# A change to a kernel

A Trainium2 kernel in raw Bass. Each change is traced through the code before it is run; then its result is given, and at the end why.

## The inputs

From the reference program:

~~~python
kernel_name = 'mk_dlrm_tower_d1_rec_r8_a4b44a'
~~~

The reference program's inputs, by name, type and shape:

~~~text
dense_ctx: float32 [512, 16]
ids: int32 [512, 32]
tbl_0: float32 [1000, 16]
tbl_1: float32 [12500, 16]
tbl_2: float32 [1250, 16]
tbl_3: float32 [12500, 16]
tbl_4: float32 [12500, 16]
tbl_5: float32 [1000, 16]
tbl_6: float32 [1250, 16]
tbl_7: float32 [1000, 16]
tbl_8: float32 [125000, 16]
tbl_9: float32 [125000, 16]
tbl_10: float32 [12500, 16]
tbl_11: float32 [12500, 16]
tbl_12: float32 [125000, 16]
tbl_13: float32 [1250, 16]
tbl_14: float32 [1250, 16]
tbl_15: float32 [12500, 16]
tbl_16: float32 [125000, 16]
tbl_17: float32 [1250, 16]
tbl_18: float32 [12500, 16]
tbl_19: float32 [12500, 16]
tbl_20: float32 [1250, 16]
tbl_21: float32 [1250, 16]
tbl_22: float32 [1000, 16]
tbl_23: float32 [1000, 16]
tbl_24: float32 [1250, 16]
tbl_25: float32 [12500, 16]
tbl_26: float32 [1000, 16]
tbl_27: float32 [1250, 16]
tbl_28: float32 [125000, 16]
tbl_29: float32 [1000, 16]
tbl_30: float32 [1000, 16]
tbl_31: float32 [12500, 16]
W_top1: float32 [272, 512]
b_top1: float32 [512]
W_top2: float32 [512, 256]
b_top2: float32 [256]
W_top3: float32 [256, 1]
L0_rec_W0: float32 [128, 1024]
L0_rec_b0: float32 [128]
L0_rec_W1: float32 [128, 2048]
L0_rec_b1: float32 [128]
L0_rec_W2: float32 [128, 2048]
L0_rec_b2: float32 [128]
~~~

## The kernel

This version passes the check below.

~~~python
from contextlib import ExitStack
import concourse.bass as bass
from concourse import mybir
F32 = mybir.dt.float32
F32R = mybir.dt.float32r
I32 = mybir.dt.int32
ALU = mybir.AluOpType
ACT = mybir.ActivationFunctionType
AX_X = mybir.AxisListType.X
P = 128
FIELDS = 32
EMB = 16
HALF = 64
COLS = 512
SAMPLES = COLS // EMB
QUARTER = P // FIELDS
LOOKUPS = SAMPLES // QUARTER
PAIR_TILES = FIELDS // 2 // QUARTER
ROWS = FIELDS + FIELDS // 2
REST = 3 * FIELDS
CROSS_TILES = FIELDS * HALF // P
UNIT = 2
UNITS = CROSS_TILES // UNIT
UNITS0 = PAIR_TILES // UNIT
KINDS = "PSPSPSPP"
SPLIT_UNITS = [k for k in range(UNITS) if KINDS[k] != "P"]
PLAIN_UNITS = [k for k in range(UNITS) if KINDS[k] == "P"]
SPLITS = len(SPLIT_UNITS)
PLAINS = len(PLAIN_UNITS)
PLAIN_RING = 4
WHOLE_RING = 3
PSUM_RING = 2
SPLIT_RING = 5
LAG = 2
LOW_LAG = 3
XREP_PARTS = 2
def kind_of(layer, c, k, chunks):
    if layer == 2 and c == chunks - 1 and KINDS[k] == "D":
        return "S"
    return KINDS[k]
def cin_tower(nc, ids, table, w0a, w0b, w0_rest, w1, w2, biases, dense,
              top1, top1_bias, top2, top2_bias, top3, out):
    chunks = ids.shape[1] // LOOKUPS - 1
    batch = chunks * SAMPLES
    hidden1 = top1.shape[1]
    hidden2 = top2.shape[2]
    tiles1 = hidden1 // P
    tiles2 = hidden2 // P
    assert chunks >= 4 and batch <= COLS
    assert tiles1 == 2 * PSUM_RING and tiles2 <= 2
    x0_dram = nc.dram_tensor("x0_rows", (chunks, ROWS, COLS), F32, kind="Internal").ap()
    plain_no, split_no, whole_no, psum_no = {}, {}, {}, {}
    def number_layer0(c):
        for k in range(UNITS0):
            plain_no[0, c, k] = len(plain_no)
    def number_cross(layer, c):
        for k in range(UNITS):
            kind = kind_of(layer, c, k, chunks)
            if kind == "P":
                plain_no[layer, c, k] = len(plain_no)
            else:
                split_no[layer, c, k] = len(split_no)
                numbers = whole_no if kind == "S" else psum_no
                numbers[layer, c, k] = len(numbers)
    number_layer0(0)
    for c in range(chunks):
        number_cross(1, c)
        if c + 1 < chunks:
            number_layer0(c + 1)
        number_cross(2, c)
    plains_to = {(2, c): plain_no[2, c, PLAIN_UNITS[-1]] + 1 for c in range(chunks)}
    splits_to = {(i, c): split_no[i, c, SPLIT_UNITS[-1]] + 1 for i in (1, 2) for c in range(chunks)}
    with ExitStack() as ctx:
        def sb(name, shape, dt=F32):
            return ctx.enter_context(nc.sbuf_tensor(name, shape, dt))
        def ps(name, cols):
            return ctx.enter_context(nc.psum_tensor(name, [P, cols], F32))
        def sem(name):
            return ctx.enter_context(nc.semaphore(name))
        idx_local = sb("idx_local", [P, (chunks + 1) * LOOKUPS], I32)
        idx = sb("idx", [P, chunks, LOOKUPS], I32)
        gathered = sb("gathered", [P, 2, LOOKUPS * EMB])
        rot = sb("rot", [P, PAIR_TILES + 1, COLS])
        rest_rot = sb("rest_rot", [FIELDS, 2, COLS])
        xrep = sb("xrep", [P, 2, CROSS_TILES, COLS])
        z_plain = sb("z_plain", [P, PLAIN_RING, UNIT, COLS])
        z_whole = sb("z_whole", [P, WHOLE_RING, UNIT, COLS])
        z_high = sb("z_high", [P, SPLIT_RING, UNIT, COLS], F32R)
        z_low = sb("z_low", [P, SPLIT_RING, UNIT, COLS], F32R)
        rest_whole = sb("rest_whole", [FIELDS, COLS])
        rest_parts = sb("rest_parts", [REST, COLS], F32R)
        kept01 = sb("kept01", [P, 2, COLS])
        kept2 = sb("kept2", [P, COLS])
        w0_sb = sb("w0_sb", [P, PAIR_TILES, P])
        w0b_sb = sb("w0b_sb", [P, PAIR_TILES, P])
        w_plain = [None] + [sb(f"w{i}_plain", [P, PLAINS, UNIT, P]) for i in (1, 2)]
        w_low = [None] + [sb(f"w{i}_low", [P, SPLITS, UNIT, P], F32R) for i in (1, 2)]
        w_high = [None] + [sb(f"w{i}_high", [P, SPLITS, UNIT, P], F32R) for i in (1, 2)]
        w_rest = sb("w_rest", [REST, P])
        w_rest_parts = sb("w_rest_parts", [REST, P], F32R)
        bias_sb = sb("bias_sb", [P, 3])
        sums01 = sb("sums01", [P, batch])
        sums2 = sb("sums2", [P, batch])
        top1_bias_sb = sb("top1_bias_sb", [P, tiles1])
        top2_bias_sb = sb("top2_bias_sb", [P, tiles2])
        top3_sb = sb("top3_sb", [P, tiles2])
        out_sb = sb("out_sb", [1, batch])
        dense_sb = sb("dense_sb", [EMB, batch])
        top1d_sb = sb("top1d_sb", [EMB, hidden1])
        staging = z_whole[:].rearrange("p r u n -> p (r u n)")[:, 0:2 * SPLITS * UNIT * P]
        staging = staging.rearrange("p (l j t n) -> p l j t n", l=2, j=SPLITS, t=UNIT)
        w_whole = [None, staging[:, 0], staging[:, 1]]
        spare = xrep[:, 0, :, :].rearrange("p j n -> p (j n)")
        top1_sb = spare[:, 0:2 * hidden1].rearrange("p (t n) -> p t n", t=2)
        top2_sb = spare[:, 2 * hidden1:2 * hidden1 + tiles1 * hidden2].rearrange("p (t n) -> p t n", t=tiles1)
        hid1 = z_plain[:].rearrange("p r u n -> p (r u) n")[:, 0:tiles1, 0:batch]
        hid2 = z_plain[:].rearrange("p r u n -> p (r u) n")[:, tiles1:tiles1 + tiles2, 0:batch]
        y = [ps("y0", COLS), ps("y1", COLS)]
        h = [ps("h0", COLS), ps("h1", COLS)]
        z_psum = ps("z_psum", PSUM_RING * UNIT * COLS)[:].rearrange("p (r u n) -> p r u n", r=PSUM_RING, u=UNIT)
        mlp = [z_psum[:, t // UNIT, t % UNIT, :] for t in range(tiles1)]
        def y_of(layer, c):
            if layer == 0:
                group = 3 * c - 1 if c else 0
            elif layer == 1:
                group = 3 * c + 1
            else:
                group = 3 * c + 3 if c + 1 < chunks else 3 * c + 2
            return y[group % 2]
        ids_loaded = sem("ids_loaded")
        w0_loaded = sem("w0_loaded")
        w_loaded = [None, sem("w1_loaded"), sem("w2_loaded")]
        bias_loaded = sem("bias_loaded")
        dense_loaded = sem("dense_loaded")
        top_loaded = sem("top_loaded")
        idx_ready = sem("idx_ready")
        rows_gathered = [sem("rows_gathered_a"), sem("rows_gathered_b")]
        x0_stored = [sem("x0_stored_a"), sem("x0_stored_b")]
        rest_loaded = sem("rest_loaded")
        rot_loaded = [sem(f"rot_loaded{k}") for k in range(UNITS0)]
        xrep_loaded = [[sem(f"xrep_loaded_{'ab'[u]}{q}") for q in range(XREP_PARTS)] for u in range(2)]
        w0_folded = sem("w0_folded")
        w_high_ready = sem("w_high_ready")
        w_low_ready = sem("w_low_ready")
        plain_made = sem("plain_made")
        plain_used = sem("plain_used")
        split_made = sem("split_made")
        high_made = sem("high_made")
        low_made_pool = sem("low_made_pool")
        low_made_dve = sem("low_made_dve")
        split_used = sem("split_used")
        rest_made = sem("rest_made")
        rest_high = sem("rest_high")
        rest_low = sem("rest_low")
        rest_used = sem("rest_used")
        h_ready = [sem("h0_ready"), sem("h1_ready")]
        kept_ready = [sem("kept0_ready"), sem("kept1_ready"), sem("kept2_ready")]
        kept01_summed = sem("kept01_summed")
        kept2_summed = sem("kept2_summed")
        hid1_acc = sem("hid1_acc")
        hid1_ready = sem("hid1_ready")
        hid2_acc = sem("hid2_acc")
        hid2_ready = sem("hid2_ready")
        score_acc = sem("score_acc")
        score_ready = sem("score_ready")
        out_stored = sem("out_stored")
        block = ctx.enter_context(nc.Block())
        @block.sync
        def _(sp):
            sp.dma_start(idx_local[:], ids).then_inc(ids_loaded, 16)
            sp.dma_start(w0_sb[:], w0a).then_inc(w0_loaded, 16)
            sp.dma_start(w0b_sb[:], w0b).then_inc(w0_loaded, 16)
            for part in range(3):
                sp.dma_start(w_rest[FIELDS * part:FIELDS * (part + 1), :], w0_rest).then_inc(w0_loaded, 16)
            sp.dma_start(bias_sb[:], biases).then_inc(bias_loaded, 16)
            for layer, w in ((1, w1), (2, w2)):
                sp.dma_start(w_whole[layer], w[:, PLAINS:UNITS]).then_inc(w_loaded[layer], 16)
                sp.dma_start(w_plain[layer][:], w[:, 0:PLAINS]).then_inc(w_loaded[layer], 16)
            sp.dma_start(dense_sb[:], dense).then_inc(dense_loaded, 16)
            sp.dma_start(top1d_sb[:], top1[2 * P:2 * P + EMB, :]).then_inc(dense_loaded, 16)
            def store_x0(c):
                u = c % 2
                sp.wait_ge(rows_gathered[u], 16 * LOOKUPS * (c // 2 + 1))
                rows = x0_dram[c].rearrange("f (s n) -> (f s) n", s=QUARTER)
                sp.dma_start(rows[0:P, :], gathered[:, u, :]).then_inc(x0_stored[u], 16)
                sp.dma_start(rows[P:ROWS * QUARTER, :], gathered[0:P // 2, u, :]).then_inc(x0_stored[u], 16)
            def load_rot(c):
                sp.wait_ge(x0_stored[c % 2], 32 * (c // 2 + 1))
                if c:
                    sp.wait_ge(rest_made, c)
                    sp.wait_ge(plain_made, plain_no[0, c - 1, UNITS0 - 1] + 1)
                at = x0_dram[c]
                def window(first_row, *dims):
                    return bass.AP(tensor=at.tensor, offset=at[first_row:first_row + 1, :].offset,
                                   ap=[[COLS * step, count] for step, count in dims] + [[1, COLS]])
                sp.dma_start(rest_rot[:], window(0, (1, FIELDS), (FIELDS // 2, 2))).then_inc(rest_loaded, 16)
                sp.dma_start(rot[:, 0, :], window(0, (1, FIELDS), (0, QUARTER))).then_inc(rot_loaded[0], 16)
                for k in range(UNITS0):
                    sp.dma_start(rot[:, 1 + UNIT * k:1 + UNIT * (k + 1), :],
                                 window(UNIT * k, (1, FIELDS), (PAIR_TILES, QUARTER), (1, UNIT))
                                 ).then_inc(rot_loaded[k], 16)
            def load_xrep(c):
                u = c % 2
                if c >= 2:
                    sp.wait_ge(plain_made, plains_to[2, c - 2])
                    sp.wait_ge(split_made, splits_to[2, c - 2])
                per = CROSS_TILES // XREP_PARTS
                for q in range(XREP_PARTS):
                    for half in range(2):
                        win = x0_dram[c][2 * per * q + half:2 * per * q + half + 1, :]
                        src = bass.AP(tensor=win.tensor, offset=win.offset,
                                      ap=[[0, HALF], [2 * COLS, per], [1, COLS]])
                        sp.dma_start(xrep[HALF * half:HALF * (half + 1), u, per * q:per * (q + 1), :],
                                     src).then_inc(xrep_loaded[u][q], 16)
            for c in range(chunks):
                store_x0(c)
                load_rot(c)
                load_xrep(c)
            sp.dma_start(top1_bias_sb[:], top1_bias).then_inc(top_loaded, 16)
            sp.dma_start(top2_bias_sb[:], top2_bias).then_inc(top_loaded, 16)
            sp.dma_start(top3_sb[:], top3).then_inc(top_loaded, 16)
            sp.wait_ge(plain_made, plains_to[2, chunks - 2])
            sp.wait_ge(split_made, splits_to[2, chunks - 2])
            sp.dma_start(top1_sb, top1[0:2 * P, :].rearrange("(t p) n -> p t n", t=2)).then_inc(top_loaded, 16)
            sp.dma_start(top2_sb, top2).then_inc(top_loaded, 16)
            sp.wait_ge(score_ready, 1)
            sp.dma_start(out, out_sb[:]).then_inc(out_stored, 16)
            sp.wait_ge(out_stored, 16)
        @block.gpsimd
        def _(pool):
            def gather(c, q):
                u = c % 2
                if q == 0 and c >= 2:
                    pool.wait_ge(x0_stored[u], 32 * (c // 2))
                nc.gpsimd.indirect_dma_start(
                    out=gathered[:, u, q * EMB:(q + 1) * EMB], out_offset=None, in_=table,
                    in_offset=bass.IndirectOffsetOnAxis(ap=idx[:, c, q:q + 1], axis=0),
                ).then_inc(rows_gathered[u], 16)
            def make_rest_low(c):
                pool.wait_ge(rest_high, 3 * c + 1)
                nc.gpsimd.tensor_tensor(out=rest_parts[0:FIELDS, :], in0=rest_whole[:],
                                        in1=rest_parts[0:FIELDS, :].bitcast(F32),
                                        op=ALU.subtract).then_inc(rest_low, 1)
            def make_lows(layer, c):
                for k in SPLIT_UNITS:
                    if kind_of(layer, c, k, chunks) == "S":
                        no = split_no[layer, c, k]
                        pool.wait_ge(high_made, no + 1)
                        nc.gpsimd.tensor_tensor(out=z_low[:, no % SPLIT_RING, :, :],
                                                in0=z_whole[:, whole_no[layer, c, k] % WHOLE_RING, :, :],
                                                in1=z_high[:, no % SPLIT_RING, :, :].bitcast(F32),
                                                op=ALU.subtract).then_inc(low_made_pool, 1)
            pool.wait_ge(ids_loaded, 16)
            starts = idx_local[:, chunks * LOOKUPS:(chunks + 1) * LOOKUPS]
            nc.gpsimd.tensor_tensor(out=idx[:],
                                    in0=idx_local[:, 0:chunks * LOOKUPS].rearrange("p (c q) -> p c q", c=chunks),
                                    in1=starts.unsqueeze(1).to_broadcast([P, chunks, LOOKUPS]),
                                    op=ALU.add).then_inc(idx_ready, 1)
            pool.wait_ge(idx_ready, 1)
            for c in range(2):
                for q in range(LOOKUPS):
                    gather(c, q)
            make_rest_low(0)
            for c in range(chunks):
                make_lows(1, c)
                if c + 1 < chunks:
                    make_rest_low(c + 1)
                if c + 2 < chunks:
                    for q in range(LOOKUPS):
                        gather(c + 2, q)
                make_lows(2, c)
        @block.vector
        def _(dve):
            def make_rest(c):
                dve.wait_ge(rest_loaded, 16 * (c + 1))
                if c:
                    dve.wait_ge(rest_low, c)
                    dve.wait_ge(rest_high, 3 * c)
                nc.vector.tensor_tensor(out=rest_whole[:], in0=rest_rot[:, 1, :],
                                        in1=rest_rot[:, 0, :], op=ALU.mult).then_inc(rest_made, 1)
            def make_layer0(c):
                for k in range(UNITS0):
                    no = plain_no[0, c, k]
                    dve.wait_ge(rot_loaded[k], (32 if k == 0 else 16) * (c + 1))
                    if no >= PLAIN_RING:
                        dve.wait_ge(plain_used, no - PLAIN_RING + 1)
                    nc.vector.tensor_tensor(
                        out=z_plain[:, no % PLAIN_RING, :, :],
                        in0=rot[:, 1 + UNIT * k:1 + UNIT * (k + 1), :],
                        in1=rot[:, 0:1, :].to_broadcast([P, UNIT, COLS]),
                        op=ALU.mult).then_inc(plain_made, 1)
            def multiply(layer, c, k, to):
                return nc.vector.tensor_tensor(
                    out=to, in0=xrep[:, c % 2, UNIT * k:UNIT * (k + 1), :],
                    in1=h[layer - 1][:].unsqueeze(1).to_broadcast([P, UNIT, COLS]), op=ALU.mult)
            def make_unit(layer, c, k):
                kind = kind_of(layer, c, k, chunks)
                if kind == "P":
                    no = plain_no[layer, c, k]
                    if no >= PLAIN_RING:
                        dve.wait_ge(plain_used, no - PLAIN_RING + 1)
                    multiply(layer, c, k, z_plain[:, no % PLAIN_RING, :, :]).then_inc(plain_made, 1)
                elif kind == "S":
                    at = whole_no[layer, c, k]
                    if at >= WHOLE_RING:
                        dve.wait_ge(low_made_pool, at - WHOLE_RING + 1)
                    multiply(layer, c, k, z_whole[:, at % WHOLE_RING, :, :]).then_inc(split_made, 1)
                else:
                    at = psum_no[layer, c, k]
                    if at >= PSUM_RING:
                        dve.wait_ge(low_made_dve, at - PSUM_RING + 1)
                    multiply(layer, c, k, z_psum[:, at % PSUM_RING, :, :]).then_inc(split_made, 1)
            def make_low(layer, c, k):
                no = split_no[layer, c, k]
                dve.wait_ge(high_made, no + 1)
                nc.vector.tensor_tensor(out=z_low[:, no % SPLIT_RING, :, :],
                                        in0=z_psum[:, psum_no[layer, c, k] % PSUM_RING, :, :],
                                        in1=z_high[:, no % SPLIT_RING, :, :].bitcast(F32),
                                        op=ALU.subtract).then_inc(low_made_dve, 1)
            def make_layer(layer, c):
                dve.wait_ge(h_ready[layer - 1], 2 * (c + 1))
                for k in range(UNITS):
                    if layer == 1 and k % (UNITS // XREP_PARTS) == 0:
                        dve.wait_ge(xrep_loaded[c % 2][k // (UNITS // XREP_PARTS)], 32 * (c // 2 + 1))
                    make_unit(layer, c, k)
                    if k >= LAG and kind_of(layer, c, k - LAG, chunks) == "D":
                        make_low(layer, c, k - LAG)
                for k in range(UNITS - LAG, UNITS):
                    if kind_of(layer, c, k, chunks) == "D":
                        make_low(layer, c, k)
            def sum_kept01(c):
                dve.wait_ge(kept_ready[0], c + 1)
                dve.wait_ge(kept_ready[1], c + 1)
                nc.vector.tensor_reduce(out=sums01[:, c * SAMPLES:(c + 1) * SAMPLES],
                                        in_=kept01[:, c % 2, :].rearrange("p (s e) -> p s e", e=EMB),
                                        axis=AX_X, op=ALU.add).then_inc(kept01_summed, 1)
            def sum_kept2(c):
                dve.wait_ge(kept_ready[2], c + 1)
                nc.vector.tensor_reduce(out=sums2[:, c * SAMPLES:(c + 1) * SAMPLES],
                                        in_=kept2[:].rearrange("p (s e) -> p s e", e=EMB),
                                        axis=AX_X, op=ALU.add).then_inc(kept2_summed, 1)
            dve.wait_ge(w0_loaded, 16 * 5)
            nc.vector.tensor_tensor(out=w0_sb[:], in0=w0_sb[:], in1=w0b_sb[:], op=ALU.add).then_inc(w0_folded, 1)
            dve.wait_ge(w_high_ready, 1)
            nc.vector.tensor_tensor(out=w_rest_parts[2 * FIELDS:REST, :], in0=w_rest[2 * FIELDS:REST, :],
                                    in1=w_rest_parts[2 * FIELDS:REST, :].bitcast(F32),
                                    op=ALU.subtract).then_inc(w_low_ready, 1)
            for layer in (1, 2):
                for j in range(SPLITS):
                    dve.wait_ge(w_high_ready, 1 + (layer - 1) * SPLITS + j + 1)
                    nc.vector.tensor_tensor(out=w_low[layer][:, j, :, :],
                                            in0=w_whole[layer][:, j, :, :],
                                            in1=w_high[layer][:, j, :, :].bitcast(F32),
                                            op=ALU.subtract).then_inc(w_low_ready, 1)
            make_rest(0)
            make_layer0(0)
            for c in range(chunks):
                make_layer(1, c)
                if c + 1 < chunks:
                    make_rest(c + 1)
                    make_layer0(c + 1)
                if c:
                    sum_kept01(c - 1)
                    sum_kept2(c - 1)
                make_layer(2, c)
            sum_kept01(chunks - 1)
            sum_kept2(chunks - 1)
            dve.wait_ge(score_acc, 1)
            nc.vector.tensor_copy(out_sb[:], y[0][0:1, 0:batch]).then_inc(score_ready, 1)
        @block.tensor
        def _(pe):
            def layer0(c):
                acc = y_of(0, c)
                if c >= 2:
                    pe.wait_ge(kept_ready[2], c - 1)
                for k in range(UNITS0):
                    no = plain_no[0, c, k]
                    pe.wait_ge(plain_made, no + 1)
                    for t in range(UNIT):
                        last = nc.tensor.matmul(acc[:], w0_sb[:, UNIT * k + t, :],
                                                z_plain[:, no % PLAIN_RING, t, :],
                                                start=k + t == 0, stop=False)
                    last.then_inc(plain_used, 1)
                pe.wait_ge(rest_low, c + 1)
                pe.wait_ge(rest_high, 3 * (c + 1))
                nc.tensor.matmul(acc[:], w_rest_parts[:], rest_parts[:],
                                 start=False, stop=True).then_inc(rest_used, 1)
            def high_products(layer, c, k):
                no = split_no[layer, c, k]
                j = SPLIT_UNITS.index(k)
                pe.wait_ge(high_made, no + 1)
                for t in range(UNIT):
                    nc.tensor.matmul(y_of(layer, c)[:], w_high[layer][:, j, t, :],
                                     z_high[:, no % SPLIT_RING, t, :], start=False, stop=False)
                    nc.tensor.matmul(y_of(layer, c)[:], w_low[layer][:, j, t, :],
                                     z_high[:, no % SPLIT_RING, t, :], start=False, stop=False)
            def low_products(layer, c, k, end=False):
                no = split_no[layer, c, k]
                j = SPLIT_UNITS.index(k)
                if kind_of(layer, c, k, chunks) == "S":
                    pe.wait_ge(low_made_pool, whole_no[layer, c, k] + 1)
                else:
                    pe.wait_ge(low_made_dve, psum_no[layer, c, k] + 1)
                for t in range(UNIT):
                    last = nc.tensor.matmul(y_of(layer, c)[:], w_high[layer][:, j, t, :],
                                            z_low[:, no % SPLIT_RING, t, :], start=False,
                                            stop=end and t == UNIT - 1)
                last.then_inc(split_used, 1)
            def plain_products(layer, c, k):
                no = plain_no[layer, c, k]
                j = PLAIN_UNITS.index(k)
                pe.wait_ge(plain_made, no + 1)
                for t in range(UNIT):
                    last = nc.tensor.matmul(y_of(layer, c)[:], w_plain[layer][:, j, t, :],
                                            z_plain[:, no % PLAIN_RING, t, :], start=k + t == 0, stop=False)
                last.then_inc(plain_used, 1)
            def cross(layer, c):
                if layer == 1:
                    pe.wait_ge(h_ready[0], 2 * (c + 1))
                    pe.wait_ge(kept_ready[0], c + 1)
                elif c < chunks - 1:
                    pe.wait_ge(h_ready[1], 2 * (c + 1))
                    pe.wait_ge(kept_ready[1], c + 1)
                else:
                    pe.wait_ge(kept_ready[2], c)
                due = []
                for k in range(UNITS):
                    if KINDS[k] == "P":
                        plain_products(layer, c, k)
                    else:
                        high_products(layer, c, k)
                        due.append(k)
                    while due and (k - due[0] >= LOW_LAG or k == UNITS - 1):
                        low_products(layer, c, due[0], end=k == UNITS - 1 and len(due) == 1)
                        due.pop(0)
            def top_dense():
                pe.wait_ge(dense_loaded, 32)
                for t in range(tiles1):
                    nc.tensor.matmul(mlp[t][:, 0:batch], top1d_sb[:, P * t:P * (t + 1)], dense_sb[:],
                                     start=True, stop=False)
            def top_first(cols, summed):
                pe.wait_ge(top_loaded, 16 * 5)
                pe.wait_ge(kept01_summed, summed)
                for t in range(tiles1):
                    nc.tensor.matmul(mlp[t][:, cols], top1_sb[:, 0, P * t:P * (t + 1)], sums01[:, cols],
                                     start=False, stop=False)
            pe.wait_ge(w0_folded, 1)
            pe.wait_ge(w_low_ready, 1)
            layer0(0)
            pe.wait_ge(w_low_ready, 1 + 2 * SPLITS)
            for c in range(chunks):
                cross(1, c)
                if c + 1 < chunks:
                    layer0(c + 1)
                else:
                    top_dense()
                    top_first(slice(0, batch - SAMPLES), c)
                cross(2, c)
            top_first(slice(batch - SAMPLES, batch), chunks)
            pe.wait_ge(kept2_summed, chunks)
            for t in range(tiles1):
                nc.tensor.matmul(mlp[t][:, 0:batch], top1_sb[:, 1, P * t:P * (t + 1)], sums2[:],
                                 start=False, stop=True).then_inc(hid1_acc, 1)
            for t in range(tiles2):
                for k in range(tiles1):
                    pe.wait_ge(hid1_ready, k + 1)
                    last = nc.tensor.matmul(h[t][:, 0:batch], top2_sb[:, k, P * t:P * (t + 1)], hid1[:, k, :],
                                            start=k == 0, stop=k == tiles1 - 1)
                last.then_inc(hid2_acc, 1)
            for k in range(tiles2):
                pe.wait_ge(hid2_ready, k + 1)
                last = nc.tensor.matmul(y[0][0:1, 0:batch], top3_sb[:, k:k + 1], hid2[:, k, :],
                                        start=k == 0, stop=k == tiles2 - 1)
            last.then_inc(score_acc, 1)
        @block.scalar
        def _(act):
            def relu(dst, src, bias):
                return nc.scalar.activation(dst, src, ACT.Relu, bias=bias)
            def round_high(dst, src):
                return nc.scalar.activation(dst, src, ACT.Copy)
            def make_high(layer, c, k):
                no = split_no[layer, c, k]
                act.wait_ge(split_made, no + 1)
                if no >= SPLIT_RING:
                    act.wait_ge(split_used, no - SPLIT_RING + 1)
                if kind_of(layer, c, k, chunks) == "S":
                    whole = z_whole[:, whole_no[layer, c, k] % WHOLE_RING, :, :]
                else:
                    whole = z_psum[:, psum_no[layer, c, k] % PSUM_RING, :, :]
                round_high(z_high[:, no % SPLIT_RING, :, :], whole).then_inc(high_made, 1)
            def make_rest_high(c, parts):
                if 0 in parts:
                    act.wait_ge(rest_made, c + 1)
                    if c:
                        act.wait_ge(rest_used, c)
                for part in parts:
                    round_high(rest_parts[FIELDS * part:FIELDS * (part + 1), :],
                               rest_whole[:]).then_inc(rest_high, 1)
            def evacuate(layer, c):
                acc = y_of(layer, c)
                if layer == 0:
                    act.wait_ge(rest_used, c + 1)
                else:
                    act.wait_ge(split_used, splits_to[1, c])
                up = slice(HALF, P)
                bias = bias_sb[up, layer:layer + 1]
                relu(h[layer][up, :], acc[up, :], bias).then_inc(h_ready[layer], 1)
                relu(h[layer][0:HALF, :], acc[up, :], bias).then_inc(h_ready[layer], 1)
                if layer == 0 and c >= 2:
                    act.wait_ge(kept01_summed, c - 1)
                relu(kept01[HALF * layer:HALF * (layer + 1), c % 2, :], acc[0:HALF, :],
                     bias_sb[0:HALF, layer:layer + 1]).then_inc(kept_ready[layer], 1)
            def evacuate2(c):
                act.wait_ge(split_used, splits_to[2, c])
                if c:
                    act.wait_ge(kept2_summed, c)
                relu(kept2[:], y_of(2, c)[:], bias_sb[:, 2:3]).then_inc(kept_ready[2], 1)
            act.wait_ge(w0_loaded, 16 * 5)
            round_high(w_rest_parts[:], w_rest[:]).then_inc(w_high_ready, 1)
            for layer in (1, 2):
                act.wait_ge(w_loaded[layer], 32)
                for j in range(SPLITS):
                    round_high(w_high[layer][:, j, :, :],
                               w_whole[layer][:, j, :, :]).then_inc(w_high_ready, 1)
            act.wait_ge(bias_loaded, 16)
            make_rest_high(0, (0, 1, 2))
            evacuate(0, 0)
            for c in range(chunks):
                for j, k in enumerate(SPLIT_UNITS):
                    make_high(1, c, k)
                    if j == 1 and c:
                        evacuate2(c - 1)
                if c + 1 < chunks:
                    make_rest_high(c + 1, (0, 1, 2))
                evacuate(1, c)
                for j, k in enumerate(SPLIT_UNITS):
                    make_high(2, c, k)
                    if j == 1 and c + 1 < chunks:
                        evacuate(0, c + 1)
            evacuate2(chunks - 1)
            act.wait_ge(top_loaded, 16 * 5)
            for t in range(tiles1):
                act.wait_ge(hid1_acc, t + 1)
                relu(hid1[:, t, :], mlp[t][:, 0:batch], top1_bias_sb[:, t:t + 1]).then_inc(hid1_ready, 1)
            for t in range(tiles2):
                act.wait_ge(hid2_acc, t + 1)
                relu(hid2[:, t, :], h[t][:, 0:batch], top2_bias_sb[:, t:t + 1]).then_inc(hid2_ready, 1)
_INS = ["ids", "table", "w0a", "w0b", "w0_rest", "w1", "w2", "biases", "dense",
        "top1", "top1_bias", "top2", "top2_bias", "top3"]
def _laid_out(inputs):
    import numpy as np
    f = {k: np.asarray(v) for k, v in inputs.items()}
    a = {}
    tables = [f[f"tbl_{i}"] for i in range(FIELDS)]
    starts = np.cumsum([0] + [t.shape[0] for t in tables[:-1]])
    batch = f["ids"].shape[0]
    chunks = batch // SAMPLES
    rows = f["ids"].T.reshape(FIELDS, chunks, QUARTER, LOOKUPS).transpose(0, 2, 1, 3).reshape(P, -1)
    offsets = np.repeat(starts.astype(rows.dtype), QUARTER * LOOKUPS).reshape(P, LOOKUPS)
    a["ids"] = np.concatenate([rows, offsets], axis=1)
    a["table"] = np.concatenate(tables, axis=0)
    w0 = f["L0_rec_W0"].reshape(P, FIELDS, FIELDS)
    g, k, t = np.meshgrid(np.arange(FIELDS), np.arange(QUARTER), np.arange(PAIR_TILES), indexing="ij")
    other = (g + PAIR_TILES * k + t) % FIELDS
    a["w0a"] = w0[:, g, other].reshape(P, P, PAIR_TILES).transpose(1, 2, 0)
    w0b = w0[:, other, g]
    w0b[:, :, 0, 0] = 0
    a["w0b"] = w0b.reshape(P, P, PAIR_TILES).transpose(1, 2, 0)
    g = np.arange(FIELDS)
    a["w0_rest"] = w0[:, g, (g + FIELDS // 2) % FIELDS].T
    for i in (1, 2):
        w = f[f"L0_rec_W{i}"].reshape(P, UNITS, UNIT, P).transpose(3, 1, 2, 0)
        a[f"w{i}"] = w[:, PLAIN_UNITS + SPLIT_UNITS]
    a["biases"] = np.stack([f[f"L0_rec_b{i}"] for i in range(3)], axis=1)
    a["dense"] = f["dense_ctx"].T
    a["top1"] = f["W_top1"]
    a["top1_bias"] = f["b_top1"].reshape(-1, P).T
    a["top2"] = f["W_top2"].reshape(-1, P, f["W_top2"].shape[1]).transpose(1, 0, 2)
    a["top2_bias"] = f["b_top2"].reshape(-1, P).T
    a["top3"] = f["W_top3"].reshape(-1, P).T
    return {k: np.ascontiguousarray(v) for k, v in a.items()}
def kernel(**inputs):
    import numpy as np
    import concourse.bacc as bacc
    from concourse.bass_utils import run_bass_kernel_spmd
    laid = _laid_out(inputs)
    batch = np.asarray(inputs["ids"]).shape[0]
    nc = bacc.Bacc("TRN2", target_bir_lowering=False, num_devices=1)
    args = [nc.dram_tensor(name, laid[name].shape, mybir.dt.from_np(laid[name].dtype),
                           kind="ExternalInput").ap() for name in _INS]
    out = nc.dram_tensor("score", (1, batch), F32, kind="ExternalOutput").ap()
    cin_tower(nc, *args, out)
    r = run_bass_kernel_spmd(nc, [{name: laid[name] for name in _INS}], core_ids=[0])
    return r.results[0]["score"].reshape(batch, 1)
~~~

## The check

Each version is built for the chip and then run in the instruction-level simulator with its race detector on. The run must end, and the outputs must be finite and agree with the reference within bounds. A version can fail by a data race, a semaphore race, a deadlock, NaN or inf, wrong values, a read of memory that it has not written, or a refusal by the build. The simulator fills memory that was never written with NaN and refuses most reads of bytes that still belong to an earlier tile.

## Change 1, to the kernel above

~~~diff
--- before.py
+++ after.py
@@ -89,6 +89,14 @@
         z_low = sb("z_low", [P, SPLIT_RING, UNIT, COLS], F32R)
         rest_whole = sb("rest_whole", [FIELDS, COLS])
         rest_parts = sb("rest_parts", [REST, COLS], F32R)
+        x_first = sb("x_first", [FIELDS, COLS])
+        x_parts = sb("x_parts", [2 * FIELDS, COLS], F32R)
+        steps = sb("steps", [2 * FIELDS, (PAIR_TILES + 1) * P], I32)
+        pick_one = sb("pick_one", [2 * FIELDS, FIELDS])
+        pick_rest = sb("pick_rest", [2 * FIELDS, FIELDS], F32R)
+        pick_pairs = sb("pick_pairs", [2 * FIELDS, PAIR_TILES + 1, P], F32R)
+        pick_field = z_high[0:2 * FIELDS, SPLIT_RING - 2:SPLIT_RING, :, :].rearrange(
+            "p r u n -> p (r u n)").rearrange("p (f n) -> p f n", f=FIELDS)
         kept01 = sb("kept01", [P, 2, COLS])
         kept2 = sb("kept2", [P, COLS])
         w0_sb = sb("w0_sb", [P, PAIR_TILES, P])
@@ -119,6 +127,14 @@
         h = [ps("h0", COLS), ps("h1", COLS)]
         z_psum = ps("z_psum", PSUM_RING * UNIT * COLS)[:].rearrange("p (r u n) -> p r u n", r=PSUM_RING, u=UNIT)
         mlp = [z_psum[:, t // UNIT, t % UNIT, :] for t in range(tiles1)]
+        def stores_to(c):
+            return (c + 1) // 2
+        COPIED_BY_DVE = (1, 2)
+        copied_no = {}
+        for k in range(UNITS):
+            copied_no[k] = sum(1 for j in range(k) if (j in COPIED_BY_DVE) == (k in COPIED_BY_DVE)) + 1
+        def copied(k):
+            return (xrep_copied_dve if k in COPIED_BY_DVE else xrep_copied_act), copied_no[k]
         def y_of(layer, c):
             if layer == 0:
                 group = 3 * c - 1 if c else 0
@@ -136,6 +152,17 @@
         idx_ready = sem("idx_ready")
         rows_gathered = [sem("rows_gathered_a"), sem("rows_gathered_b")]
         x0_stored = [sem("x0_stored_a"), sem("x0_stored_b")]
+        steps_ready = sem("steps_ready")
+        rests_ready = sem("rests_ready")
+        picks_ready = sem("picks_ready")
+        first_loaded = sem("first_loaded")
+        first_high = sem("first_high")
+        first_low = sem("first_low")
+        first_spread = sem("first_spread")
+        first_copied = sem("first_copied")
+        xrep_spread = sem("xrep_spread")
+        xrep_copied_act = sem("xrep_copied_act")
+        xrep_copied_dve = sem("xrep_copied_dve")
         rest_loaded = sem("rest_loaded")
         rot_loaded = [sem(f"rot_loaded{k}") for k in range(UNITS0)]
         xrep_loaded = [[sem(f"xrep_loaded_{'ab'[u]}{q}") for q in range(XREP_PARTS)] for u in range(2)]
@@ -184,9 +211,14 @@
                 rows = x0_dram[c].rearrange("f (s n) -> (f s) n", s=QUARTER)
                 sp.dma_start(rows[0:P, :], gathered[:, u, :]).then_inc(x0_stored[u], 16)
                 sp.dma_start(rows[P:ROWS * QUARTER, :], gathered[0:P // 2, u, :]).then_inc(x0_stored[u], 16)
+            def load_first():
+                sp.wait_ge(rows_gathered[0], 16 * LOOKUPS)
+                for s in range(QUARTER):
+                    sp.dma_start(x_first[:, LOOKUPS * EMB * s:LOOKUPS * EMB * (s + 1)],
+                                 gathered[s::QUARTER, 0, :]).then_inc(first_loaded, 16)
             def load_rot(c):
-                sp.wait_ge(x0_stored[c % 2], 32 * (c // 2 + 1))
-                if c:
+                sp.wait_ge(x0_stored[c % 2], 32 * stores_to(c))
+                if c > 1:
                     sp.wait_ge(rest_made, c)
                     sp.wait_ge(plain_made, plain_no[0, c - 1, UNITS0 - 1] + 1)
                 at = x0_dram[c]
@@ -212,7 +244,8 @@
                                       ap=[[0, HALF], [2 * COLS, per], [1, COLS]])
                         sp.dma_start(xrep[HALF * half:HALF * (half + 1), u, per * q:per * (q + 1), :],
                                      src).then_inc(xrep_loaded[u][q], 16)
-            for c in range(chunks):
+            load_first()
+            for c in range(1, chunks):
                 store_x0(c)
                 load_rot(c)
                 load_xrep(c)
@@ -230,8 +263,10 @@
         def _(pool):
             def gather(c, q):
                 u = c % 2
-                if q == 0 and c >= 2:
-                    pool.wait_ge(x0_stored[u], 32 * (c // 2))
+                if q == 0 and c == 2:
+                    pool.wait_ge(first_loaded, 16 * QUARTER)
+                elif q == 0 and c > 2:
+                    pool.wait_ge(x0_stored[u], 32 * stores_to(c - 2))
                 nc.gpsimd.indirect_dma_start(
                     out=gathered[:, u, q * EMB:(q + 1) * EMB], out_offset=None, in_=table,
                     in_offset=bass.IndirectOffsetOnAxis(ap=idx[:, c, q:q + 1], axis=0),
@@ -250,6 +285,11 @@
                                                 in0=z_whole[:, whole_no[layer, c, k] % WHOLE_RING, :, :],
                                                 in1=z_high[:, no % SPLIT_RING, :, :].bitcast(F32),
                                                 op=ALU.subtract).then_inc(low_made_pool, 1)
+            nc.gpsimd.iota(steps[:, 0:PAIR_TILES * P].rearrange("p (t g k) -> p t g k", t=PAIR_TILES, k=QUARTER),
+                           [[1, PAIR_TILES], [1, FIELDS], [PAIR_TILES, QUARTER]], base=2 * FIELDS,
+                           channel_multiplier=-1).then_inc(steps_ready, 1)
+            nc.gpsimd.iota(steps[:, PAIR_TILES * P:PAIR_TILES * P + FIELDS], [[1, FIELDS]], base=2 * FIELDS,
+                           channel_multiplier=-1).then_inc(steps_ready, 1)
             pool.wait_ge(ids_loaded, 16)
             starts = idx_local[:, chunks * LOOKUPS:(chunks + 1) * LOOKUPS]
             nc.gpsimd.tensor_tensor(out=idx[:],
@@ -260,7 +300,6 @@
             for c in range(2):
                 for q in range(LOOKUPS):
                     gather(c, q)
-            make_rest_low(0)
             for c in range(chunks):
                 make_lows(1, c)
                 if c + 1 < chunks:
@@ -271,17 +310,60 @@
                 make_lows(2, c)
         @block.vector
         def _(dve):
+            def make_picks():
+                used = steps[:, 0:PAIR_TILES * P + FIELDS]
+                dve.wait_ge(steps_ready, 2)
+                nc.vector.tensor_scalar(used, used, FIELDS - 1, None, ALU.bitwise_and).then_inc(rests_ready, 1)
+                dve.wait_ge(rests_ready, 1)
+                nc.vector.tensor_scalar(pick_one[:], steps[:, PAIR_TILES * P:PAIR_TILES * P + FIELDS], 0, None,
+                                        ALU.is_equal).then_inc(picks_ready, 1)
+                nc.vector.tensor_scalar(pick_pairs[:, 1:PAIR_TILES + 1, :],
+                                        steps[:, 0:PAIR_TILES * P].rearrange("p (t n) -> p t n", t=PAIR_TILES), 0,
+                                        None, ALU.is_equal).then_inc(picks_ready, 1)
+                dve.wait_ge(picks_ready, 1)
+                nc.vector.tensor_copy(pick_pairs[:, 0, :].rearrange("p (g k) -> p g k", k=QUARTER),
+                                      pick_one[:].unsqueeze(2).to_broadcast([2 * FIELDS, FIELDS, QUARTER])
+                                      ).then_inc(picks_ready, 1)
+                nc.vector.tensor_copy(pick_field,
+                                      pick_one[:].unsqueeze(2).to_broadcast([2 * FIELDS, FIELDS, HALF])
+                                      ).then_inc(picks_ready, 1)
+                half = FIELDS // 2
+                nc.vector.tensor_copy(pick_rest[:, 0:half], pick_one[:, half:FIELDS]).then_inc(picks_ready, 1)
+                nc.vector.tensor_copy(pick_rest[:, half:FIELDS], pick_one[:, 0:half]).then_inc(picks_ready, 1)
+            def make_first():
+                dve.wait_ge(first_high, 1)
+                nc.vector.tensor_tensor(out=x_parts[FIELDS:2 * FIELDS, :], in0=x_first[:],
+                                        in1=x_parts[0:FIELDS, :].bitcast(F32),
+                                        op=ALU.subtract).then_inc(first_low, 1)
+                dve.wait_ge(first_copied, 1)
+                for k in range(UNITS0):
+                    dve.wait_ge(first_spread, 2 + k)
+                    nc.vector.tensor_tensor(
+                        out=z_plain[:, plain_no[0, 0, k] % PLAIN_RING, :, :], in0=z_psum[:, k, :, :],
+                        in1=rot[:, 0:1, :].to_broadcast([P, UNIT, COLS]),
+                        op=ALU.mult).then_inc(plain_made, 1)
+                dve.wait_ge(first_spread, 2 + UNITS0)
+                nc.vector.tensor_tensor(out=rest_whole[:], in0=x_first[:], in1=h[1][0:FIELDS, :],
+                                        op=ALU.mult).then_inc(rest_made, 1)
+            def copy_xrep(k):
+                dve.wait_ge(xrep_spread, k + 1)
+                nc.vector.tensor_copy(xrep[:, 0, UNIT * k:UNIT * (k + 1), :],
+                                      z_psum[:, k % PSUM_RING, :, :]).then_inc(xrep_copied_dve, 1)
+            def make_first_rest_low():
+                dve.wait_ge(rest_high, 1)
+                nc.vector.tensor_tensor(out=rest_parts[0:FIELDS, :], in0=rest_whole[:],
+                                        in1=rest_parts[0:FIELDS, :].bitcast(F32),
+                                        op=ALU.subtract).then_inc(rest_low, 1)
             def make_rest(c):
-                dve.wait_ge(rest_loaded, 16 * (c + 1))
-                if c:
-                    dve.wait_ge(rest_low, c)
-                    dve.wait_ge(rest_high, 3 * c)
+                dve.wait_ge(rest_loaded, 16 * c)
+                dve.wait_ge(rest_low, c)
+                dve.wait_ge(rest_high, 3 * c)
                 nc.vector.tensor_tensor(out=rest_whole[:], in0=rest_rot[:, 1, :],
                                         in1=rest_rot[:, 0, :], op=ALU.mult).then_inc(rest_made, 1)
             def make_layer0(c):
                 for k in range(UNITS0):
                     no = plain_no[0, c, k]
-                    dve.wait_ge(rot_loaded[k], (32 if k == 0 else 16) * (c + 1))
+                    dve.wait_ge(rot_loaded[k], (32 if k == 0 else 16) * c)
                     if no >= PLAIN_RING:
                         dve.wait_ge(plain_used, no - PLAIN_RING + 1)
                     nc.vector.tensor_tensor(
@@ -320,8 +402,10 @@
             def make_layer(layer, c):
                 dve.wait_ge(h_ready[layer - 1], 2 * (c + 1))
                 for k in range(UNITS):
-                    if layer == 1 and k % (UNITS // XREP_PARTS) == 0:
-                        dve.wait_ge(xrep_loaded[c % 2][k // (UNITS // XREP_PARTS)], 32 * (c // 2 + 1))
+                    if layer == 1 and c == 0:
+                        dve.wait_ge(*copied(k))
+                    elif layer == 1 and k % (UNITS // XREP_PARTS) == 0:
+                        dve.wait_ge(xrep_loaded[c % 2][k // (UNITS // XREP_PARTS)], 32 * stores_to(c))
                     make_unit(layer, c, k)
                     if k >= LAG and kind_of(layer, c, k - LAG, chunks) == "D":
                         make_low(layer, c, k - LAG)
@@ -339,6 +423,7 @@
                 nc.vector.tensor_reduce(out=sums2[:, c * SAMPLES:(c + 1) * SAMPLES],
                                         in_=kept2[:].rearrange("p (s e) -> p s e", e=EMB),
                                         axis=AX_X, op=ALU.add).then_inc(kept2_summed, 1)
+            make_picks()
             dve.wait_ge(w0_loaded, 16 * 5)
             nc.vector.tensor_tensor(out=w0_sb[:], in0=w0_sb[:], in1=w0b_sb[:], op=ALU.add).then_inc(w0_folded, 1)
             dve.wait_ge(w_high_ready, 1)
@@ -352,8 +437,10 @@
                                             in0=w_whole[layer][:, j, :, :],
                                             in1=w_high[layer][:, j, :, :].bitcast(F32),
                                             op=ALU.subtract).then_inc(w_low_ready, 1)
-            make_rest(0)
-            make_layer0(0)
+            make_first()
+            copy_xrep(COPIED_BY_DVE[0])
+            make_first_rest_low()
+            copy_xrep(COPIED_BY_DVE[1])
             for c in range(chunks):
                 make_layer(1, c)
                 if c + 1 < chunks:
@@ -369,6 +456,30 @@
             nc.vector.tensor_copy(out_sb[:], y[0][0:1, 0:batch]).then_inc(score_ready, 1)
         @block.tensor
         def _(pe):
+            def spread_pairs():
+                pe.wait_ge(picks_ready, 6)
+                pe.wait_ge(first_high, 1)
+                pe.wait_ge(first_low, 1)
+                nc.tensor.matmul(y[1][:], pick_pairs[:, 0, :], x_parts[:],
+                                 start=True, stop=True).then_inc(first_spread, 1)
+                for k in range(UNITS0):
+                    for t in range(UNIT):
+                        last = nc.tensor.matmul(z_psum[:, k, t, :], pick_pairs[:, 1 + UNIT * k + t, :], x_parts[:],
+                                                start=True, stop=True)
+                    last.then_inc(first_spread, 1)
+                nc.tensor.matmul(h[1][0:FIELDS, :], pick_rest[:], x_parts[:],
+                                 start=True, stop=True).then_inc(first_spread, 1)
+            def spread_xrep(k):
+                if k < PSUM_RING:
+                    pe.wait_ge(plain_made, k + 1)
+                else:
+                    pe.wait_ge(*copied(k - PSUM_RING))
+                for t in range(UNIT):
+                    fields = slice(2 * (UNIT * k + t), 2 * (UNIT * k + t) + 2)
+                    last = nc.tensor.matmul(z_psum[:, k % PSUM_RING, t, :],
+                                            pick_field[:, fields, :].rearrange("p f n -> p (f n)"),
+                                            x_parts[:], start=True, stop=True)
+                last.then_inc(xrep_spread, 1)
             def layer0(c):
                 acc = y_of(0, c)
                 if c >= 2:
@@ -381,6 +492,8 @@
                                                 z_plain[:, no % PLAIN_RING, t, :],
                                                 start=k + t == 0, stop=False)
                     last.then_inc(plain_used, 1)
+                    if c == 0:
+                        spread_xrep(k)
                 pe.wait_ge(rest_low, c + 1)
                 pe.wait_ge(rest_high, 3 * (c + 1))
                 nc.tensor.matmul(acc[:], w_rest_parts[:], rest_parts[:],
@@ -446,7 +559,10 @@
                                      start=False, stop=False)
             pe.wait_ge(w0_folded, 1)
             pe.wait_ge(w_low_ready, 1)
+            spread_pairs()
             layer0(0)
+            for k in range(UNITS0, UNITS):
+                spread_xrep(k)
             pe.wait_ge(w_low_ready, 1 + 2 * SPLITS)
             for c in range(chunks):
                 cross(1, c)
@@ -488,6 +604,10 @@
                 else:
                     whole = z_psum[:, psum_no[layer, c, k] % PSUM_RING, :, :]
                 round_high(z_high[:, no % SPLIT_RING, :, :], whole).then_inc(high_made, 1)
+            def copy_xrep(k):
+                act.wait_ge(xrep_spread, k + 1)
+                round_high(xrep[:, 0, UNIT * k:UNIT * (k + 1), :],
+                           z_psum[:, k % PSUM_RING, :, :]).then_inc(xrep_copied_act, 1)
             def make_rest_high(c, parts):
                 if 0 in parts:
                     act.wait_ge(rest_made, c + 1)
@@ -523,10 +643,19 @@
                     round_high(w_high[layer][:, j, :, :],
                                w_whole[layer][:, j, :, :]).then_inc(w_high_ready, 1)
             act.wait_ge(bias_loaded, 16)
+            act.wait_ge(first_loaded, 16 * QUARTER)
+            round_high(x_parts[0:FIELDS, :], x_first[:]).then_inc(first_high, 1)
+            act.wait_ge(first_spread, 1)
+            round_high(rot[:, 0, :], y[1][:]).then_inc(first_copied, 1)
+            copy_xrep(0)
             make_rest_high(0, (0, 1, 2))
             evacuate(0, 0)
+            copies = [k for k in range(1, UNITS) if k not in COPIED_BY_DVE]
             for c in range(chunks):
                 for j, k in enumerate(SPLIT_UNITS):
+                    if c == 0:
+                        for at in copies[2 * j:2 * j + 2]:
+                            copy_xrep(at)
                     make_high(1, c, k)
                     if j == 1 and c:
                         evacuate2(c - 1)
~~~

### Trace

1. The diff in order.
 - New SBUF tiles: `x_first`, `x_parts`, `steps`, `pick_one`, `pick_rest`, `pick_pairs`. `pick_field` is a view of `z_high` slots 3 and 4 on partitions 0-63.
 - Helpers `stores_to`, `copied_no`, `copied`, and eleven new semaphores.
 - Sync: `load_first` reads `gathered[s::QUARTER, 0, :]`. `load_rot` changes its `x0_stored` count and its guard from `if c:` to `if c > 1:`. The loop starts at chunk 1.
 - Pool: gather waits change, two iotas write `steps`, and `make_rest_low(0)` is removed.
 - Vector: `make_picks`, `make_first`, `copy_xrep` and `make_first_rest_low` are added; the wait counts for rest, rot and xrep change.
 - Tensor: `spread_pairs` writes `y[1]`, `z_psum` and `h[1][0:32]`; `spread_xrep` writes `z_psum`.
 - Scalar: it writes `x_parts`, `rot[:, 0, :]` and `xrep[:, 0]`, with copies interleaved with `make_high`.

2. Space. `batch <= COLS` bounds the sum, so batch 512 and chunks 16 are taken.
 - Indices and gathered: 544+512+1024 = 2080 bytes per partition.
 - rot 10240, rest_rot 4096, xrep 65536, z_plain 16384, z_whole 12288, z_high and z_low 40960: running total 151584.
 - rest tiles 4096, kept tiles 6144, w0 tiles 4096, w_plain 10240, low and high weights 12288, w_rest tiles 1024: 189472.
 - sums 4096; out, dense and top1d 6144; biases about 60: about 199772.
 - New tiles: 2048+2048+2560+128+128+2560 = 9472, giving about 209244 against about 212,800. It fits by about 3.6 KB.

3. Pick values. `base=64`, minus the partition (0..63), stays at 1 or more. AND 31 gives (g+4k+t-p) mod 32, so the pick is 1 at p ≡ g+4k+t. `window(UNIT * k, (1, FIELDS), (PAIR_TILES, QUARTER), (1, UNIT))` loads row g+4k+t for the same slot. `pick_rest` swaps halves and picks (g+16)%32, as `rest_rot[:, 1, :]` did. In `pick_field`, tile j takes fields 2j and 2j+1, each 64 columns wide, as `load_xrep` does. The values agree. `x_parts` carries the high part and the remainder, so the fp32 sum restores x closely.

4. `x_first[f, 128s+n] = gathered[4f+s, n]` matches the `(f s) n` store layout. The DMA steps partitions through dim 0 only. `first_loaded` reaches 4*16 = 64, which ACT and `gather(2, 0)` await.

5. Operand legality. Each new DVE op has at most one PSUM input: `z_psum` with `rot`, or `x_first` with `h[1]`. The two SBUF inputs of the low-part subtract both start at partition 0. The new tensor outputs are one bank each. Pool touches no PSUM.

6. Could `pick_field` be overwritten too soon? Splits 0, 1, 2 use `z_high` slots 0-2. Split 3 is the first of layer 2, after `evacuate(1, 0)` waits `split_used` 3, and PE reached that after all eight spreads. Closed.

7. Is there a cycle at startup? ACT: `first_high`; DVE: `first_low`; PE: four `first_spread` increments with no further wait. ACT copies `y[1]`. DVE waits `first_copied`, then counts 2, 3, 4. PE `spread_xrep(0)` needs `plain_made` 1 and `spread_xrep(1)` needs 2. DVE copies unit 1, waits `rest_high` 1, and gives `rest_low` 1, so `layer0(0)` finishes. Spread 2 needs ACT copy 1, spreads 3 and 4 need DVE copies 1 and 2, spread 5 needs ACT 2, spread 6 needs ACT 3 and spread 7 needs ACT 4. ACT copies are 0, then 3,4 before `make_high` of unit 1, 5,6 before unit 3, and 7 before unit 5. The DVE products those `make_high` calls need depend only on copies already made. No cycle.

8. PSUM banks. Spread k writes the banks of slot k%2 only after that slot's reader has incremented (`plain_made` or `copied`). `y[1]` is rewritten in `cross(1, 0)`, after `h_ready[0]` 2, which ACT raises after its copy. `h[1]` is read by DVE before `rest_made`, and ACT writes it later. Ordered.

9. Counts with chunk 0 gone from the DMA path. `stores_to(1)`=1, `stores_to(2)`=1, `stores_to(3)`=2; the stores for u=1 are chunks 1 and 3, and for u=0 they start at chunk 2. `xrep_loaded` takes 32 per visit. `rest_loaded` at 16*c and `rot_loaded` at 32*c or 16*c match loads beginning at chunk 1.

10. What went with the narrowed guard? Formerly `load_rot(1)` waited `rest_made` 1 and `plain_made` 2 before overwriting `rot`. Now for c = 1 the only wait is `x0_stored[1]` at 32. Is `rot` free at that time? No DMA filled it for chunk 0, but the new ACT line `round_high(rot[:, 0, :], y[1][:])` writes slot 0, and `make_first` reads `rot[:, 0:1, :]` twice on DVE. The DMA `sp.dma_start(rot[:, 0, :], window(...))` of chunk 1 writes the same bytes.

11. Can anything earlier on the sync queue order it? Its waits before this point are `rows_gathered[0]` 128, `rows_gathered[1]` 128 and `x0_stored[1]` 32. Pool issues both gathers after `idx_ready` alone, and the stores depend only on gathers. None depends on `first_copied`, `first_high` or `plain_made`. In the other direction, ACT waits `first_loaded` and `first_spread`, and DVE waits `rot_loaded` only in `make_layer0(1)`, after `make_first`. So the DMA write is unordered both with ACT's write and with DVE's reads. The slot 1-4 loads and `rest_rot` have no chunk 0 user, so only slot 0 conflicts.

12. For c = 2 the guard returns with `rest_made` 2 and `plain_made` at the end of chunk 1's layer 0 products, so later trips are safe. `load_xrep(1)` writes half u=1, apart from ACT's and DVE's writes to u=0.

13. Weighing. Space, operands, values, counts and progress close. The missing ordering on `rot[:, 0, :]` exists on every schedule, whatever the timing. Wrong products could follow if the DMA lands before ACT's copy or between it and DVE's reads, but the race detector should object first. Forecast: a data race on `rot` slot 0.

Verdict before the run: it fails with a data race (chance of passing: 4 in 100).

### Result

The version failed with a data race.

~~~text
RaceCondition: Single-core race (core 0)
WRITE(rot) without proper synchronization with prior op READ(rot) which is DVE instruction #18, but this WRITE is only synchronized with DVE instructions through #0. The current op is SDMA packets on HWDGE queue of SP (qSPDynamicHW) engines 0,1,2,3,4,5,6,7,8,9,10,11,12,13,14,15 (#20 on engine 0).
Prior Instruction I-977 : DVE TensorTensor wait:S[first_spread]>=3 out=[dt.float32@z_plain_set+1024:[[4096, 128], [1, 1024]]] in=[dt.float32@z_psum_set+1024:[[2048, 128], [1, 1024]], dt.float32@rot_set:[[2560, 128], [0, 2], [1, 512]]] op=AluOpType.mult  update:S[plain_made]++1
Current Instruction I-75 :  SP DMACopy out=[dt.float32@rot_set:[[2560, 128], [1, 1], [1, 512]]] in=[dt.float32@x0_rows_set+24576:[[512, 32], [0, 4], [1, 512]]] queue=qSPDynamicHW mode=Copy oob_is_err=True cce_op=AluOpType.bypass single_packet=False ant_dge_precooked=False  update:S[rot_loaded0]+=16
~~~

## Trying a fix

Steps 10 and 11 found it: I-75 is chunk 1's load into slot 0 of `rot`, and I-977 is the second `make_first` product, waiting `first_spread` 3. The line `if c > 1:` drops the waits; restoring `if c:` makes the sync queue wait for `plain_made` 2.

~~~diff
--- before.py
+++ after.py
@@ -219,5 +219,5 @@
             def load_rot(c):
                 sp.wait_ge(x0_stored[c % 2], 32 * stores_to(c))
-                if c > 1:
+                if c:
                     sp.wait_ge(rest_made, c)
                     sp.wait_ge(plain_made, plain_no[0, c - 1, UNITS0 - 1] + 1)
~~~

For chunk 1 the waits become `rest_made` 1 and `plain_made` 2. Both `rot` reads precede the second count, and ACT's write precedes them through `first_copied`. The producers need `load_first` and weight loads issued earlier on the sync queue, so no cycle appears. Space and semaphore totals are unchanged. What remains is a second fault hidden by the early stop, in the PSUM handovers or picked values; their recount finds none. Chance of passing: 91 in 100.

The patched version passed the check.

The run confirms that the two waits order chunk 1's overwrite of slot 0, and that no second fault shows in the simulator; the patched version was not run on a chip. The patch cures the fault, with a little order to spare: chunk 1's loads of `rest_rot` and `rot` slots 1-4 now also wait, though chunk 0 never uses those bytes. That early overlap, `load_xrep(1)` behind it included, is given up.

## Why change 1 failed

The rule is in the Trainium skill's page "Trainium Architecture — The Big Picture": engines synchronize only through semaphores, and unsynchronized access to the same memory is a real hazard. Before the change, `if c:` protected slot 0, since every load after the first waited for the DVE products that read it. A chip could multiply chunk 0 by chunk 1 rows, or lose the chunk 1 load under ACT's late write, depending on timing (not run).

The trace in hindsight. The forecast was right. Steps 10 and 11 decided it: the first finds that chunk 1 lost the wait for `plain_made` 2, the second that no other sync wait (`rows_gathered` 128 twice, `x0_stored[1]` 32) depends on ACT or DVE. They hold. Recounted: the space sum is about 209244 with 9472 new bytes, and spreads 5, 6 and 7 need ACT copies 2, 3 and 4.

The pass of the patched version settles in the simulator the doubts on space, startup progress, PSUM reuse, the `pick_field` overlay and the pick values of steps 2 to 9. The pair of ACT write against DMA write, named in step 11, is not in the message; the patch orders it as well, since `plain_made` follows `first_copied`.

To carry over. When a change replaces a buffer's first DMA load with an on-chip write, check that the next load into it still waits for the new writer and readers, especially where a guard such as `if c:` is narrowed because the first load is gone.
